# A change to a kernel

A Trainium2 kernel in raw Bass. Each change is traced through the code before it is run; then its result is given, and at the end why.

## The inputs

From the reference program:

~~~python
kernel_name = 'mk_xattn_seq_d1_seqx_r4_860e7f'
~~~

The reference program's inputs, by name, type and shape:

~~~text
x: float32 [8, 256, 320]
ctx_2048: float32 [8, 120, 512]
fside_Bx4x4_0: float32 [8, 4, 4]
L0_xattn_w_q: float32 [320, 320]
L0_xattn_w_k: float32 [512, 320]
L0_xattn_w_v: float32 [512, 320]
L0_xattn_w_k_ip: float32 [512, 320]
L0_xattn_w_v_ip: float32 [512, 320]
L0_xattn_w_out: float32 [320, 320]
L0_xattn_b_out: float32 [320]
~~~

## The kernel

This version passes the check below. Parts that the changes do not touch are left out, as marked.

~~~python
from contextlib import ExitStack
import concourse.bass as bass
from concourse import mybir
F32 = mybir.dt.float32
F32R = mybir.dt.float32r
ALU = mybir.AluOpType
ACT = mybir.ActivationFunctionType
X = mybir.AxisListType.X
P = 128
B, S, D, C = 8, 256, 320, 512
H, DH = 20, 16
TEXT, IP = 112, 8
KEYS = TEXT + IP
BOX = IP // 2
GRID = 16
PAIRS = H // 2
QT = S // P
CC = C // P
XC = 3
DP = XC * P
GROUP = 4
GROUPS = H // GROUP
HPC = P // DH
SCALE = float(DH) ** -0.5
NEG = -10000.0 / SCALE
STACK = 3 * 32
SHIFT = 4
IDENT = 0
XG = IDENT + P
YG = XG + 1
NEG_SECOND = YG + QT
NEG_LOWER = NEG_SECOND + 1
SHIFT_ROWS = NEG_LOWER + 1
SUM_COLS = SHIFT_ROWS + 2
BLOCK = SUM_COLS + 3 * 32
CONSTS = BLOCK + DP
# ... lines 37 to 58 left out
def build(nc, xT, x, ctxT, ctx_ipT, bbox, wq, wk, wv, wk_ip, wv_ip, w_out, b_out, consts, out):
    ctx = ExitStack()
    with ctx:
        def sb(name, shape, dt=F32):
            return ctx.enter_context(nc.sbuf_tensor(name, shape, dt))
        def sem(name):
            return ctx.enter_context(nc.semaphore(name))
        k_dram = nc.dram_tensor("k_dram", (2, PAIRS, 2, DH, B, KEYS), F32, kind="Internal").ap()
        vip_dram = nc.dram_tensor("vip_dram", (IP, B, DP), F32, kind="Internal").ap()
        q_dram = nc.dram_tensor("q_dram", (2, 2, DP // 32, 32, S), F32, kind="Internal").ap()
        shift_dram = nc.dram_tensor("shift_dram", (2, 2, PAIRS, S), F32, kind="Internal").ap()
        con = sb("con", [P, CONSTS])
        ident = con[:, IDENT:IDENT + P]
# ... lines 72 to 78 left out
        vr = ctx_hl[:, 0, 0:B * DP].bitcast(F32).rearrange("p (b n) -> p b n", b=B)
# ... lines 80 to 88 left out
        ot, oi, on = (late[:, n * XC * S:(n + 1) * XC * S].rearrange("p (c n) -> p c n", c=XC) for n in range(3))
# ... lines 90 to 107 left out
        ks = [sb("ks0", [P, PAIRS, 2, KEYS], F32R),
              key_w_flat[:, 0:PAIRS * 2 * KEYS].rearrange("p (a s n) -> p a s n", a=PAIRS, s=2)]
# ... lines 110 to 114 left out
        ipe = sb("ipe", [P, QT, H, IP])
        ipm = sb("ipm", [P, QT, H])
        ipz = sb("ipz", [P, QT, H])
        ipr = sb("ipr", [P, QT, H])
        ipp = sb("ipp", [P, QT, XC * HPC, IP])
        pip = sb("pip", [P, XC, S], F32R)
        vipn = sb("vipn", [B * IP, DP])
        vm = sb("vm", [P, DP])
        vip_h, vip_l = (sb(n, [P, DP], F32R) for n in ("vip_h", "vip_l"))
        on_h, on_l = (ctx_hl[:, 1, n * XC * S:(n + 1) * XC * S].rearrange("p (c n) -> p c n", c=XC) for n in range(2))
        log_z = sb("log_z", [P, 2, S])
        zr = sb("zr", [P, S])
        xb = sb("xb", [P, QT, D])
        bank = [ctx.enter_context(nc.psum_tensor(f"bank{i}", [P, 512], F32)) for i in range(8)]
# ... lines 129 to 131 left out
        spare = bank[6:8]
# ... lines 133 to 139 left out
        zeroed, ones_set, mask_ready, mask_step = (sem(n) for n in ("zeroed", "ones_set", "mask_ready", "mask_step"))
# ... lines 141 to 146 left out
        a_ready, a_max, a_used = sem("a_ready"), sem("a_max"), sem("a_used")
        shift_ready, sh_done, sl_done, shift_in = (sem(n) for n in ("shift_ready", "sh_done", "sl_done", "shift_in"))
        shift_stored = sem("shift_stored")
        ipm_done, ipd_done, ipe_done, ipz_done, ipr_done, ipp_done = (
            sem(n) for n in ("ipm_done", "ipd_done", "ipe_done", "ipz_done", "ipr_done", "ipp_done"))
        ipt_ready, pih_done, pil_done = sem("ipt_ready"), sem("pih_done"), sem("pil_done")
        vm_done, viph_done, vip_done = sem("vm_done"), sem("viph_done"), sem("vip_done")
        oip_ready, oi_done = sem("oip_ready"), sem("oi_done")
        b_ready, p_done, z_ready, oz_ready = (sem(n) for n in ("b_ready", "p_done", "z_ready", "oz_ready"))
        log_done, seed_done, zr_done, rz_done = (sem(n) for n in ("log_done", "seed_done", "zr_done", "rz_done"))
# ... lines 157 to 164 left out
        K_SPLIT = len(splits)
        splits.append((wq_in, 16, wq_h[:], wq_l[:], w_raw[:, 0, 0:XC, :]))
        Q_SPLIT = len(splits)
        splits.append((wv_in, 16, wv_h[:], wv_l[:], w_raw[:, 1, :, 0:D]))
        V_SPLIT = len(splits)
        splits.append((vip_w_in, 16, wkip_h[:], wkip_l[:], ctx_raw[:, :, 0:DP]))
        VIP_SPLIT = len(splits)
# ... lines 172 to 174 left out
        def chunk_heads(c):
            if c < 2:
                return [(j, 4 * c + j, ab, ab) for ab in range(2) for j in range(4)]
            return [(j, 8 + j // 2, j % 2, 2) for j in range(4)]
        def exists(b):
            return not isinstance(b, int) or 0 <= b < B
        def b_banks(b):
            return b_bank if exists(b + 1) else b_bank + a_bank
        def sums_apart(b, c):
            return not exists(b + 1) and c > 0
        def sums(b, k, c):
            return a_bank[c - 1][:, 0:S] if sums_apart(b, c) else oz_bank[(k + c) % 2][:, S:2 * S]
        def ip_bank(b, k, part):
            return oz_bank[(k + part) % 2] if exists(b + 2) else spare[part]
        def every_step(engine, step):
            step(0, 0)
            with engine.Fori(0, (B - 4) // 2) as i:
                step(2 * i + 1, 1)
                step(2 * i + 2, 0)
            for b in range(B - 3, B):
                step(b, b % 2)
        block = ctx.enter_context(nc.Block())
        @block.sync
        def _(sp):
# ... lines 199 to 215 left out
            def keys(c, k, blk):
                for ab in range(2):
                    r = 32 * blk + DH * ab
                    sp.dma_start(ks[k][r:r + DH, :, ab, :].bitcast(F32),
                                 k_dram[blk % 2, :, ab, :, c, :].rearrange("p d n -> d p n")).then_inc(ks_in, 16)
            def store_queries(c, k):
                if not (isinstance(c, int) and c < 2):
                    sp.wait_ge(qs_in, 16 * 3 * (c - 1))
                for part, (done, tile) in enumerate(((qh_done, q_h), (ql_done, q_l))):
                    sp.wait_ge(done, 2 * (c + 1))
                    sp.dma_start(q_dram[k, part].rearrange("(m j) r n -> (j r) m n", m=XC),
                                 tile[:].bitcast(F32)).then_inc(q_stored, 16)
            def queries(c, k):
                sp.wait_ge(q_stored, 16 * 2 * (c + 1))
                for blk, part in enumerate((0, 0, 1)):
                    sp.dma_start(qs[k][32 * blk:32 * blk + 32, :, :].bitcast(F32),
                                 q_dram[k, part, 0:PAIRS].rearrange("a r n -> r a n")).then_inc(qs_in, 16)
            def store_shifts(c):
                if not (isinstance(c, int) and c == 0):
                    sp.wait_ge(shift_in, 16 * c)
                sp.wait_ge(sh_done, c + 1)
                sp.wait_ge(sl_done, c + 1)
                sp.dma_start(shift_dram.rearrange("s a p n -> (a p) s n"),
                             shift[:].bitcast(F32)).then_inc(shift_stored, 16)
            def shifts(c, k):
                sp.wait_ge(shift_stored, 16 * (c + 1))
                sp.dma_start(qs[k][STACK:STACK + SHIFT, :, :].bitcast(F32),
                             shift_dram.rearrange("s a p n -> (s a) p n")).then_inc(shift_in, 16)
            def store(b):
                sp.wait_ge(y_done, QT * (b + 1))
                sp.dma_start(out[b].rearrange("(t p) d -> p t d", p=P), y[:]).then_inc(y_stored, 16)
            def residual(b):
                if not (isinstance(b, int) and b == 0):
                    sp.wait_ge(xb_done, b)
                sp.dma_start(x_res[:], x[b].rearrange("(t p) d -> p t d", p=P)).then_inc(xres_in, 16)
            def load_x(c):
                sp.wait_ge(xl_done, 2 * c)
                sp.wait_ge(xh_done, c)
                sp.dma_start(x_raw[:], xT[c]).then_inc(x_in, 16)
# ... lines 255 to 278 left out
            def store_keys(m, batches):
                n = min(P, D - m * P)
                for part, tile in enumerate((kc_h[m], kc_l[m])):
                    sp.dma_start(k_dram[part].rearrange("p a d b n -> (p a d) b n")[m * P:m * P + n, batches],
                                 tile[0:n, batches].bitcast(F32)).then_inc(k_stored, 16)
            for m in range(XC):
                sp.wait_ge(kh_done, 2 * m + 3)
                sp.wait_ge(kl_done, 2 * m + 3)
                store_keys(m, slice(0, 2))
            store_queries(0, 0)
            sp.wait_ge(zeroed, 4)
            sp.wait_ge(k_stored, 16 * 2 * XC)
            for blk in range(3):
                keys(0, 0, blk)
            queries(0, 0)
            store_keys(0, slice(2, B))
            sp.wait_ge(zeroed, 5)
            sp.wait_ge(ks_in, 16 * 6)
            for blk in range(3):
                keys(1, 1, blk)
# ... lines 299 to 306 left out
            def load_vr(batches, loaded):
                for n in range(2):
                    sp.dma_start(vr[64 * n:64 * n + 64, batches],
                                 vip_dram[:, batches].unsqueeze(0).to_broadcast([HPC, IP, batches.stop - batches.start, DP])
                                 ).then_inc(loaded, 16)
# ... lines 312 to 323 left out
        def _(pe):
            def three(out_ap, products, start=True, stop=True):
                for n, (lhsT, rhs) in enumerate(products):
                    mm = pe.matmul(out_ap, lhsT, rhs, start=start and n == 0, stop=stop and n == len(products) - 1)
                return mm
            def image_keys():
                pe.wait_ge(high, K_SPLIT)
                pe.wait_ge(low, K_SPLIT)
                for m in range(XC):
                    mm = three(spare[0][:, 64 * m:64 * m + 64],
                               [(w[:, j, m * P:(m + 1) * P], t[:, j, 0:B * IP]) for j in range(CC)
                                for w, t in ((wkip_h, cip_h), (wkip_h, cip_l), (wkip_l, cip_h))])
                mm.then_inc(k_ready, 1)
# ... lines 337 to 350 left out
            def image_values():
                pe.wait_ge(high, VIP_SPLIT)
                pe.wait_ge(low, VIP_SPLIT)
                three(spare[1][:, 0:DP],
                      [(t[:, j, :], w[:, j, :]) for j in range(CC)
                       for t, w in ((cip_h, wvip_h), (cip_h, wvip_l), (cip_l, wvip_h))]).then_inc(vipn_ready, 1)
            def project_q(c):
                pe.wait_ge(xh_done, c + 1)
                pe.wait_ge(xl_done, 2 * (c + 1))
                for m in range(XC):
                    cols = slice(m * P, (m + 1) * P)
                    prods = [(w[:, j, cols], t[:, j, :]) for j in range(2)
                             for w, t in ((wq_h, x_h), (wq_h, x_l), (wq_l, x_h))]
                    prods += [(wq_h[:, 2, cols], x_l[:, 2, :]), (wq_l[:, 2, cols], x_l[:, 2, :])]
                    mm = three(spare[m // 2][:, S * (m % 2):S * (m % 2) + S], prods)
                    if m:
                        mm.then_inc(q_ready, 1)
            def project_v(b):
                if b >= 4:
                    pe.wait_ge(va_done, b - 3)
                n = slice(b * TEXT, (b + 1) * TEXT)
                three(v_bank[b % 4][0:TEXT, 0:D],
                      [(t[:, j, n], w[:, j, :]) for j in range(CC)
                       for t, w in ((ctx_h, wv_h), (ctx_h, wv_l), (ctx_l, wv_h))]).then_inc(va_ready, 1)
            def score_a(c, k, n):
# ... lines 376 to 381 left out
                for p in range(2):
                    mm = pe.matmul(a_bank[n % 2][:, 2 * KEYS * p:2 * KEYS * (p + 1)],
                                   qs[k][0:STACK, 2 * g + p, t * P:(t + 1) * P],
                                   ks[k][0:STACK, 2 * g + p, :, :].rearrange("p a n -> p (a n)"),
                                   start=True, stop=True)
                mm.then_inc(a_ready, 1)
            def transpose_max(c):
                pe.wait_ge(a_max, 2 * GROUPS * (c + 1))
                for t in range(QT):
                    mm = pe.transpose(spare[1][0:H, t * P:(t + 1) * P], negmax[:, t].rearrange("p a n -> p (a n)"), ident)
                mm.then_inc(shift_ready, 1)
            def score_b(b, k, p):
                if p == 0:
                    pe.wait_ge(shift_in, 16 * (b + 1))
                banks = b_banks(b)
                if p >= len(banks):
                    pe.wait_ge(p_done, PAIRS * b + p + 1 - len(banks))
                elif p < 2 and not (isinstance(b, int) and b == 0):
                    pe.wait_ge(p_done, PAIRS * b + p - 1)
                for ab in range(2):
                    mm = pe.matmul(banks[p % len(banks)][0:TEXT, S * ab:S * ab + S],
                                   ks[k][0:STACK + SHIFT, p, ab, 0:TEXT],
                                   qs[k][0:STACK + SHIFT, p, :], start=True, stop=True)
                mm.then_inc(b_ready, 1)
            def transpose_ip(b, k, part):
                if part == 0:
                    pe.wait_ge(con_in, 16)
                    pe.wait_ge(ipp_done, b + 1)
                for c in (2,) if part == 0 else (0, 1):
                    for t in range(QT):
                        at = S * (c % 2) + t * P
                        mm = pe.transpose(ip_bank(b, k, part)[0:HPC * IP, at:at + P],
                                          ipp[:, t, HPC * c:HPC * (c + 1), :].rearrange("p h n -> p (h n)"), ident)
                mm.then_inc(ipt_ready, 1)
            def image_out(b, part):
                if part == 0:
                    pe.wait_ge(pih_done, 2 * (b + 1))
                    pe.wait_ge(pil_done, 2 * (b + 1))
                    pe.wait_ge(vip_done, b + 1)
                for c in (0, 1) if part == 0 else (2,):
                    cols = slice(c * P, (c + 1) * P)
                    mm = three(spare[1 - part][:, S * (c % 2):S * (c % 2) + S],
                               [(w[:, cols], pip[:, c, :]) for w in (vip_h, vip_l)])
                mm.then_inc(oip_ready, 1)
            def text_out(b, k, c):
                pe.wait_ge(p_done, PAIRS * b + (4, 8, 10)[c])
                if c == 0:
                    pe.wait_ge(v_done, b + 1)
                if c < 2 and exists(b + 2):
                    pe.wait_ge(pil_done, 2 * b + c + 1)
                if c == 2 or not (isinstance(b, int) and b == 0):
                    pe.wait_ge(ot_done, XC * b + c - 1)
                heads = chunk_heads(c)
                for n, (j, p, ab, _) in enumerate(heads):
                    mm = pe.matmul(oz_bank[(k + c) % 2][32 * j:32 * j + 32, 0:S], v[k][:, 2 * p + ab, :],
                                   probs[:, p, S * ab:S * ab + S],
                                   start=n < 4, stop=n >= len(heads) - 4, skip_group_check=True)
                if sums_apart(b, c):
                    mm.then_inc(oz_ready, 1)
            def text_sums(b, k, c):
                apart = sums_apart(b, c)
                if apart:
                    pe.wait_ge(p_done, PAIRS * b + (4, 8, 10)[c])
                heads = chunk_heads(c)
                for n, (j, p, ab, cols) in enumerate(heads):
                    mm = pe.matmul(sums(b, k, c)[32 * j:32 * j + 32, :],
                                   con[0:TEXT, SUM_COLS + 32 * cols:SUM_COLS + 32 * cols + 32],
                                   probs[:, p, S * ab:S * ab + S],
                                   start=apart and n < 4, stop=n >= len(heads) - 4, skip_group_check=True)
                mm.then_inc(z_ready if apart else oz_ready, 1)
            def project_out(b, t, chunks=range(XC)):
                q = slice(t * P, (t + 1) * P)
                for j in chunks:
                    if t == 0:
                        pe.wait_ge(onh_done, XC * b + j + 1)
                        pe.wait_ge(onl_done, XC * b + j + 1)
                    prods = (((on_h, wo_h), (on_h, wo_l), (on_l, wo_h)) if j < XC - 1 else
                             ((on_l, wo_h), (on_l, wo_l)))
                    mm = three(spare[t][:, 0:D], [(o[:, j, q], w[:, j, :]) for o, w in prods],
                               start=j == 0, stop=j == XC - 1)
                if j == XC - 1:
                    mm.then_inc(out_ready, 1)
            def step(b, k):
# ... lines 465 to 471 left out
                def more_a(n):
                    for _ in range(n):
                        score_a(c, 1 - k, a.pop(0))
                def both(p):
                    more_a(1)
                    score_b(b, k, p)
# ... lines 478 to 519 left out
                both(6)
                if exists(b + 2):
                    pe.wait_ge(ql_done, 2 * (b + 3))
                image_out(b, 0)
                both(7)
                image_out(b, 1)
                both(8)
                both(9)
                pe.wait_ge(oi_done, 2 * b + 1)
                transpose_max(c)
                if exists(b - 1):
                    pe.wait_ge(oi_done, 2 * b + 2)
                    project_out(b - 1, 0)
                    pe.wait_ge(sl_done, c + 1)
# ... lines 534 to 537 left out
            def last_step(b, k):
                score_b(b, k, 4)
                score_b(b, k, 5)
                text_out(b, k, 0)
                score_b(b, k, 6)
                score_b(b, k, 7)
                text_sums(b, k, 0)
                score_b(b, k, 8)
                pe.wait_ge(pil_done, 2 * (b + 1))
                project_out(b - 1, 0)
                score_b(b, k, 9)
                project_out(b - 1, 1)
                text_sums(b, k, 1)
                pe.wait_ge(y_done, QT * b)
                image_out(b, 0)
                image_out(b, 1)
                text_out(b, k, 1)
                text_sums(b, k, 2)
                text_out(b, k, 2)
# ... lines 557 to 586 left out
        def _(act):
            copy = nc.scalar.copy
            nc.scalar.preload_act_table_set("natural_log_exp_and_others")
            def split(n):
                loaded, count, hi, _, raw = splits[n]
                act.wait_ge(loaded, count)
                copy(hi, raw).then_inc(high, 1)
            def split_x(c):
                act.wait_ge(x_in, 16 * (c + 1))
                copy(x_h[:], x_raw[:]).then_inc(xh_done, 1)
# ... lines 597 to 613 left out
            def high_q(c, part):
                act.wait_ge(q_ready, 2 * c + part + 1)
                if part == 0 and not (isinstance(c, int) and c == 0):
                    act.wait_ge(q_stored, 32 * c)
                if part == 0:
                    copy(q_h[:, 0:2, :], spare[0][:].rearrange("p (m n) -> p m n", m=2)).then_inc(qh_done, 1)
                else:
                    copy(q_h[:, 2, :], spare[1][:, 0:S]).then_inc(qh_done, 1)
            def values(c, k):
                if not (isinstance(c, int) and c < 2):
                    act.wait_ge(oz_ready, XC * (c - 1))
                src = v_all[:, c]
                copy(v[k][:, 0:16:2, 0:DH], src[:, 0:16:2, :])
                copy(v[k][:, 1:16:2, DH:32], src[:, 1:16:2, :])
                copy(v[k][:, 16:H, 0:DH], src[:, 16:H, :])
                copy(v[k][:, 16:H, DH:32], src[:, 16:H, :]).then_inc(v_done, 1)
            def high_shift(c):
                act.wait_ge(shift_ready, c + 1)
                if not (isinstance(c, int) and c == 0):
                    act.wait_ge(shift_stored, 16 * c)
                copy(shift[:, 0], spare[1][0:H, 0:S]).then_inc(sh_done, 1)
            def image_exp(c):
                act.wait_ge(ipd_done, c + 1)
                if not (isinstance(c, int) and c == 0):
                    act.wait_ge(ipp_done, c)
                nc.scalar.activation(ipe[:], ipd[:], ACT.Exp, scale=SCALE).then_inc(ipe_done, 1)
            def probabilities(b, p):
                act.wait_ge(b_ready, PAIRS * b + p + 1)
                if p in (0, 4, 8) and not (isinstance(b, int) and b == 0):
                    act.wait_ge(oz_ready, XC * (b - 1) + p // 4 + 1)
                nc.scalar.activation(probs[:, p, :], b_banks(b)[p % len(b_banks(b))][0:TEXT, :], ACT.Exp,
                                     scale=SCALE).then_inc(p_done, 1)
            def high_ip(b, k, part):
                act.wait_ge(ipt_ready, 2 * b + part + 1)
                if part == 0:
                    if not (isinstance(b, int) and b == 0):
                        act.wait_ge(oip_ready, 2 * b)
                    copy(pip[0:64, 2, :], ip_bank(b, k, 0)[0:64, 0:S]).then_inc(pih_done, 1)
                else:
                    copy(pip[0:64, 0:2, :],
                         ip_bank(b, k, 1)[0:64, :].rearrange("p (m n) -> p m n", m=2)).then_inc(pih_done, 1)
            def image_part(b, part):
                act.wait_ge(oip_ready, 2 * b + part + 1)
                if part == 0:
                    if not (isinstance(b, int) and b == 0):
                        act.wait_ge(on_done, XC * b)
                    copy(oi[:, 0:2, :], spare[1][:].rearrange("p (m n) -> p m n", m=2)).then_inc(oi_done, 1)
                else:
                    copy(oi[:, 2, :], spare[0][:, 0:S]).then_inc(oi_done, 1)
            def high_out(b, c):
                act.wait_ge(on_done, XC * b + c + 1)
                if c == 0 and not (isinstance(b, int) and b == 0):
                    act.wait_ge(out_ready, QT * b)
                copy(on_h[:, c, :], on[:, c, :]).then_inc(onh_done, 1)
            def seed(b, k, c):
                turn = (k + c) % 2
# ... lines 670 to 680 left out
            def step(b, k):
# ... lines 682 to 690 left out
                if not exists(c):
                    last_step(b, k)
                    return
                high_ip(b, k, 0)
                high_ip(b, k, 1)
                if not exists(b - 1):
                    probabilities(b, 0)
                    probabilities(b, 1)
# ... lines 699 to 722 left out
            def last_step(b, k):
                probabilities(b, 2)
                probabilities(b, 3)
                high_out(b - 1, 1)
                high_ip(b, k, 0)
                high_ip(b, k, 1)
                high_out(b - 1, 2)
                probabilities(b, 4)
                probabilities(b, 5)
                probabilities(b, 6)
                seed(b, k, 0)
                probabilities(b, 7)
                probabilities(b, 8)
                probabilities(b, 9)
                seed(b, k, 1)
                image_part(b, 0)
                image_part(b, 1)
                seed(b, k, 2)
                for chunk in range(XC):
                    high_out(b, chunk)
            def copy_v(b):
                act.wait_ge(va_ready, b + 1)
                copy(v_all[:, b], v_bank[b % 4][0:TEXT, 0:D].rearrange("p (h d) -> p h d", h=H)).then_inc(va_done, 1)
            high_q(0, 0)
            high_q(0, 1)
# ... lines 748 to 753 left out
            act.wait_ge(vipn_ready, 1)
            copy(vipn[:], spare[1][0:B * IP, 0:DP]).then_inc(vipn_done, 1)
            copy_v(3)
            high_q(1, 0)
# ... lines 758 to 760 left out
            act.wait_ge(q_ready, 4)
            split_x(2)
            act.wait_ge(va_done, B)
            act.wait_ge(zeroed, 4)
            values(0, 0)
            high_shift(0)
            image_exp(0)
            every_step(act, step)
        @block.vector
        def _(dve):
            sub = lambda o, a, b: nc.vector.tensor_tensor(o, a, b, ALU.subtract)
            def split_x(c):
                dve.wait_ge(xh_done, c + 1)
                nc.vector.scalar_tensor_tensor(x_l[:, 2, :], x_h[:, 2, :], con[:, NEG_LOWER:NEG_LOWER + 1],
                                               x_raw[:, 2, :], ALU.mult, ALU.add).then_inc(xl_done, 1)
            def split(n):
                _, _, hi, lo, raw = splits[n]
                dve.wait_ge(high, n + 1)
                sub(lo, raw, hi).then_inc(low, 1)
            for n in range(K_SPLIT):
                split(n)
# ... lines 782 to 785 left out
            def chained(ins):
                nonlocal steps
                steps += 1
                ins.then_inc(mask_step, 1)
                dve.wait_ge(mask_step, steps)
# ... lines 791 to 816 left out
            def low_q(c, part):
                dve.wait_ge(qh_done, 2 * c + part + 1)
                if part == 0:
                    sub(q_l[:, 0:2, :], spare[0][:].rearrange("p (m n) -> p m n", m=2), q_h[:, 0:2, :]).then_inc(ql_done, 1)
                else:
                    sub(q_l[:, 2, :], spare[1][:, 0:S], q_h[:, 2, :]).then_inc(ql_done, 1)
            def read_a(c, n):
# ... lines 824 to 830 left out
                nc.vector.tensor_reduce(negmax[:, t, :, 2 * g:2 * g + 2].rearrange("p a q -> p q a"),
                                        s[:, :, 0:TEXT].rearrange("p (q a) n -> p q a n", a=2), X, ALU.max,
                                        negate=True).then_inc(a_max, 1)
                nc.vector.tensor_tensor(ips[:, t, heads, :], s[:, :, TEXT:KEYS],
                                        mask[:, t, c, :].unsqueeze(1).to_broadcast([P, GROUP, IP]),
                                        ALU.add).then_inc(a_used, 1)
            def image_max(c):
                dve.wait_ge(a_used, 2 * GROUPS * (c + 1))
                nc.vector.tensor_reduce(ipm[:], ips[:], X, ALU.max).then_inc(ipm_done, 1)
            def low_shift(c):
                dve.wait_ge(sh_done, c + 1)
                sub(shift[:, 1], spare[1][0:H, 0:S], shift[:, 0]).then_inc(sl_done, 1)
            def image_sum(c):
                dve.wait_ge(ipe_done, c + 1)
                nc.vector.tensor_reduce(ipz[:], ipe[:], X, ALU.add).then_inc(ipz_done, 1)
                dve.wait_ge(ipz_done, c + 1)
                if not (isinstance(c, int) and c == 0):
                    dve.wait_ge(ipp_done, c)
                nc.vector.reciprocal(ipr[:], ipz[:]).then_inc(ipr_done, 1)
            def low_ip(b, k, part):
                dve.wait_ge(pih_done, 2 * b + part + 1)
                if part == 0:
                    sub(pip[64:P, 2, :], ip_bank(b, k, 0)[0:64, 0:S], pip[0:64, 2, :]).then_inc(pil_done, 1)
                else:
                    sub(pip[64:P, 0:2, :], ip_bank(b, k, 1)[0:64, :].rearrange("p (m n) -> p m n", m=2),
                        pip[0:64, 0:2, :]).then_inc(pil_done, 1)
            def normalise(b, k, c):
                dve.wait_ge(seed_done, XC * b + c + 1)
                r, turn = XC * b + c, (k + c) % 2
                nc.vector.tensor_tensor(zr[:], sums(b, k, c), rz[:, turn, :], ALU.mult).then_inc(zr_done, 1)
                dve.wait_ge(zr_done, r + 1)
                nc.vector.scalar_tensor_tensor(rz[:, turn, :], zr[:], -2.0, rz[:, turn, :],
                                               ALU.add, ALU.mult).then_inc(rz_done, 1)
                dve.wait_ge(rz_done, r + 1)
                if c == 0 and not (isinstance(b, int) and b == 0):
                    dve.wait_ge(on_done, XC * b)
                dve.wait_ge(oz_ready, r + 1)
                nc.vector.scalar_tensor_tensor(ot[:, c, :], oz_bank[turn][:, 0:S], -1.0, rz[:, turn, :],
                                               ALU.mult, ALU.mult).then_inc(ot_done, 1)
            def add_image(b, c):
                dve.wait_ge(ot_done, XC * b + c + 1)
                dve.wait_ge(oi_done, 2 * b + 1 + c // 2)
                nc.vector.tensor_tensor(on[:, c, :], ot[:, c, :], oi[:, c, :], ALU.add).then_inc(on_done, 1)
            def low_out(b, c):
                dve.wait_ge(onh_done, XC * b + c + 1)
                sub(on_l[:, c, :], on[:, c, :], on_h[:, c, :]).then_inc(onl_done, 1)
            def last_chunk_out(b):
                dve.wait_ge(onh_done, XC * (b + 1))
                if not (isinstance(b, int) and b == 0):
                    dve.wait_ge(out_ready, QT * b)
                nc.vector.scalar_tensor_tensor(on_l[:, 2, :], on_h[:, 2, :], con[:, NEG_SECOND:NEG_SECOND + 1],
                                               on[:, 2, :], ALU.mult, ALU.add).then_inc(onl_done, 1)
            def add_residual(b, t):
                dve.wait_ge(out_ready, QT * b + t + 1)
                if t == 0:
                    dve.wait_ge(xb_done, b + 1)
                    if not (isinstance(b, int) and b == 0):
                        dve.wait_ge(y_stored, 16 * b)
                nc.vector.tensor_tensor(y[:, t, :], spare[t][:, 0:D], xb[:, t, :], ALU.add).then_inc(y_done, 1)
            def step(b, k):
                c = b + 1
                reads = [n for n in range(2 * GROUPS) if exists(c)]
                def some_a(n):
                    for _ in range(n):
                        if reads:
                            read_a(c, reads.pop(0))
                if not exists(c):
                    dve.wait_ge(on_done, XC * (b - 1) + 2)
                    add_image(b - 1, 2)
                some_a(2)
                low_ip(b, k, 0)
                some_a(1)
                low_ip(b, k, 1)
                some_a(1)
                if exists(b + 2):
                    low_q(b + 2, 0)
                    low_q(b + 2, 1)
# ... lines 908 to 932 left out
                    normalise(b, k, 2)
                    add_image(b, 2)
            def ones(k):
                dve.wait_ge(zeroed, k + 4)
                for ab in range(2):
                    nc.vector.tensor_copy(
                        ks[k][STACK:STACK + SHIFT, :, ab, :],
                        con[STACK:STACK + SHIFT, SHIFT_ROWS + ab:SHIFT_ROWS + ab + 1].unsqueeze(2)
                        .to_broadcast([SHIFT, PAIRS, KEYS])).then_inc(ones_set, 1)
            low_q(0, 0)
            low_q(0, 1)
# ... lines 944 to 959 left out
        @block.gpsimd
        def _(pool):
            sub = lambda o, a, b: nc.gpsimd.tensor_tensor(o, a, b, ALU.subtract)
            for tile in (v[0], v[1], ipp, ks[0]):
                nc.gpsimd.memset(tile[:].bitcast(F32) if tile is ks[0] else tile[:], 0.0).then_inc(zeroed, 1)
            def split_x(c):
                pool.wait_ge(xh_done, c + 1)
                sub(x_l[:, 0:2, :], x_raw[:, 0:2, :], x_h[:, 0:2, :]).then_inc(xl_done, 1)
            def image_values(c):
                pool.wait_ge(vr_first_in if isinstance(c, int) and c == 0 else vr_in, 32)
                if not (isinstance(c, int) and c == 0):
                    pool.wait_ge(vip_done, c)
                nc.gpsimd.tensor_tensor(vm[:], vr[:, c], con[:, BLOCK:BLOCK + DP], ALU.mult).then_inc(vm_done, 1)
                if not (isinstance(c, int) and c == 0):
                    pool.wait_ge(oip_ready, 2 * c)
                pool.wait_ge(vm_done, c + 1)
                nc.gpsimd.tensor_tensor(vip_h[:], vm[:], con[:, BLOCK:BLOCK + DP], ALU.mult).then_inc(viph_done, 1)
                pool.wait_ge(viph_done, c + 1)
                sub(vip_l[:], vm[:], vip_h[:]).then_inc(vip_done, 1)
            def image_shift(c):
                pool.wait_ge(ipm_done, c + 1)
                if not (isinstance(c, int) and c == 0):
                    pool.wait_ge(ipe_done, c)
                nc.gpsimd.tensor_tensor(ipd[:], ips[:], ipm[:].unsqueeze(3).to_broadcast([P, QT, H, IP]),
                                        ALU.subtract).then_inc(ipd_done, 1)
            def image_norm(c):
                pool.wait_ge(ipr_done, c + 1)
                if not (isinstance(c, int) and c == 0):
                    pool.wait_ge(ipt_ready, 2 * c)
                nc.gpsimd.tensor_tensor(ipp[:, :, 0:H, :], ipe[:], ipr[:].unsqueeze(3).to_broadcast([P, QT, H, IP]),
                                        ALU.mult).then_inc(ipp_done, 1)
            def residual(b):
                pool.wait_ge(xres_in, 16 * (b + 1))
                if not (isinstance(b, int) and b == 0):
                    pool.wait_ge(y_done, QT * b)
                else:
                    pool.wait_ge(bias_in, 16)
                nc.gpsimd.tensor_tensor(xb[:], x_res[:], bias[:].unsqueeze(1).to_broadcast([P, QT, D]),
                                        ALU.add).then_inc(xb_done, 1)
            def output(b, c):
                pool.wait_ge(ot_done, XC * b + c + 1)
                pool.wait_ge(oi_done, 2 * b + 1 + c // 2)
                if c == 0 and not (isinstance(b, int) and b == 0):
                    pool.wait_ge(onl_done, XC * b)
                nc.gpsimd.tensor_tensor(on[:, c, :], ot[:, c, :], oi[:, c, :], ALU.add).then_inc(on_done, 1)
                if c < 2:
                    pool.wait_ge(onh_done, XC * b + c + 1)
                    sub(on_l[:, c, :], on[:, c, :], on_h[:, c, :]).then_inc(onl_done, 1)
            def step(b, k):
                if exists(b + 3):
                    split_x(b + 3)
                if exists(b + 1):
                    image_values(b + 1)
                    image_shift(b + 1)
                    output(b, 0)
                    image_norm(b + 1)
                    output(b, 1)
                    if exists(b + 2):
                        output(b, 2)
                residual(b)
            split_x(0)
            pool.wait_ge(k_ready, 7)
            nc.gpsimd.memset(ks[1][:].bitcast(F32), 0.0).then_inc(zeroed, 1)
            split_x(1)
            split_x(2)
            image_shift(0)
            image_norm(0)
            image_values(0)
            every_step(pool, step)
def kernel(x, ctx_2048, fside_Bx4x4_0, L0_xattn_w_q, L0_xattn_w_k, L0_xattn_w_v, L0_xattn_w_k_ip,
           L0_xattn_w_v_ip, L0_xattn_w_out, L0_xattn_b_out):
    import numpy as np
    import concourse.bacc as bacc
    from concourse.bass_utils import run_bass_kernel_spmd
    x, ctx_all, box = (np.ascontiguousarray(a) for a in (x, ctx_2048, fside_Bx4x4_0))
    wq, wk, wv, wk_ip, wv_ip, w_out, b_out = (np.ascontiguousarray(a) for a in (
        L0_xattn_w_q, L0_xattn_w_k, L0_xattn_w_v, L0_xattn_w_k_ip, L0_xattn_w_v_ip, L0_xattn_w_out, L0_xattn_b_out))
    def by_chunk(rows):
        return np.ascontiguousarray(rows.reshape(-1, P, rows.shape[1]).transpose(1, 0, 2))
    def padded(w):
        return np.pad(w, ((0, 0), (0, DP - D)))
    rows = np.r_[0:D, 2 * P:D]
    out_rows = np.r_[0:2 * P, np.concatenate([np.r_[h * DH:(h + 1) * DH, h * DH:(h + 1) * DH] for h in range(16, H)])]
    xT = x.transpose(0, 2, 1)[:, rows, :].reshape(B, XC, P, S).transpose(0, 2, 1, 3)
    arrays = {
        "xT": xT,
        "x": x,
        "ctxT": by_chunk(ctx_all[:, :TEXT].reshape(B * TEXT, C).T),
        "ctx_ipT": by_chunk(np.tile(ctx_all[:, TEXT:].transpose(2, 1, 0).reshape(C, IP * B), (1, 2))),
        "bbox": box.reshape(B * BOX * 4),
        "wq": by_chunk(padded(wq)[rows]),
        "wk": by_chunk(padded(wk)),
        "wv": by_chunk(wv),
        "wk_ip": by_chunk(padded(wk_ip)),
        "wv_ip": by_chunk(wv_ip[:, out_rows]),
        "w_out": by_chunk(w_out[out_rows]),
        "b_out": b_out,
        "consts": constants(),
    }
    nc = bacc.Bacc("TRN2", target_bir_lowering=False, num_devices=1)
    args = []
    for name, a in arrays.items():
        arrays[name] = a = np.ascontiguousarray(a)
        args.append(nc.dram_tensor(name, a.shape, mybir.dt.from_np(a.dtype), kind="ExternalInput").ap())
    args.append(nc.dram_tensor("out", (B, S, D), F32, kind="ExternalOutput").ap())
    build(nc, *args)
    r = run_bass_kernel_spmd(nc, [arrays], core_ids=[0])
    return r.results[0]["out"]
~~~

## The check

Each version is built for the chip and then run in the instruction-level simulator with its race detector on. The run must end, and the outputs must be finite and agree with the reference within bounds. A version can fail by a data race, a semaphore race, a deadlock, NaN or inf, wrong values, a read of memory that it has not written, or a refusal by the build. The simulator fills memory that was never written with NaN and refuses most reads of bytes that still belong to an earlier tile. The race detector takes semaphore waits and drains, with what follows from them, as order. Queue order serves between TensorE's matmuls and transposes, except in the row-tile case below; on another engine it does not order a compute instruction's write after an earlier compute instruction's read, whatever the distance. It also counts as data races, when nothing orders them, two engines on one PSUM bank and 32-partition quadrant, reads included; two matmuls from different row tiles of one tiling mode into one bank and quadrant; and two Pool instructions in which different Q7 cores both read or both write the same 16 partitions, the cores being counted from each operand's start partition. A wait on an engine's compute instruction covers its earlier compute instructions. Most reads of SBUF or PSUM bytes last written under another tensor's name are refused, padding included.

## Change 1, to the kernel above

~~~diff
--- before.py
+++ after.py
@@ -116,11 +116,10 @@
         ipm = sb("ipm", [P, QT, H])
         ipz = sb("ipz", [P, QT, H])
         ipr = sb("ipr", [P, QT, H])
-        ipp = sb("ipp", [P, QT, XC * HPC, IP])
-        pip = sb("pip", [P, XC, S], F32R)
+        ipp = sb("ipp", [P, QT, H, IP])
+        pip = sb("pip", [P, 2, S])
         vipn = sb("vipn", [B * IP, DP])
-        vm = sb("vm", [P, DP])
-        vip_h, vip_l = (sb(n, [P, DP], F32R) for n in ("vip_h", "vip_l"))
+        vm = [sb(f"vm{n}", [P, DP]) for n in range(2)]
         on_h, on_l = (ctx_hl[:, 1, n * XC * S:(n + 1) * XC * S].rearrange("p (c n) -> p c n", c=XC) for n in range(2))
         log_z = sb("log_z", [P, 2, S])
         zr = sb("zr", [P, S])
@@ -149,8 +148,7 @@
         shift_stored = sem("shift_stored")
         ipm_done, ipd_done, ipe_done, ipz_done, ipr_done, ipp_done = (
             sem(n) for n in ("ipm_done", "ipd_done", "ipe_done", "ipz_done", "ipr_done", "ipp_done"))
-        ipt_ready, pih_done, pil_done = sem("ipt_ready"), sem("pih_done"), sem("pil_done")
-        vm_done, viph_done, vip_done = sem("vm_done"), sem("viph_done"), sem("vip_done")
+        ipt_ready, pip_done, vm_done = sem("ipt_ready"), sem("pip_done"), sem("vm_done")
         oip_ready, oi_done = sem("oip_ready"), sem("oi_done")
         b_ready, p_done, z_ready, oz_ready = (sem(n) for n in ("b_ready", "p_done", "z_ready", "oz_ready"))
         log_done, seed_done, zr_done, rz_done = (sem(n) for n in ("log_done", "seed_done", "zr_done", "rz_done"))
@@ -286,13 +284,13 @@
                 sp.wait_ge(kl_done, 2 * m + 3)
                 store_keys(m, slice(0, 2))
             store_queries(0, 0)
-            sp.wait_ge(zeroed, 4)
+            sp.wait_ge(zeroed, 3)
             sp.wait_ge(k_stored, 16 * 2 * XC)
             for blk in range(3):
                 keys(0, 0, blk)
             queries(0, 0)
             store_keys(0, slice(2, B))
-            sp.wait_ge(zeroed, 5)
+            sp.wait_ge(zeroed, 4)
             sp.wait_ge(ks_in, 16 * 6)
             for blk in range(3):
                 keys(1, 1, blk)
@@ -407,28 +405,27 @@
                 if part == 0:
                     pe.wait_ge(con_in, 16)
                     pe.wait_ge(ipp_done, b + 1)
-                for c in (2,) if part == 0 else (0, 1):
-                    for t in range(QT):
-                        at = S * (c % 2) + t * P
-                        mm = pe.transpose(ip_bank(b, k, part)[0:HPC * IP, at:at + P],
-                                          ipp[:, t, HPC * c:HPC * (c + 1), :].rearrange("p h n -> p (h n)"), ident)
+                h0, rows = ((0, P), (16, 32))[part]
+                for t in range(QT):
+                    mm = pe.transpose(ip_bank(b, k, part)[0:rows, t * P:(t + 1) * P],
+                                      ipp[:, t, h0:h0 + rows // IP, :].rearrange("p h n -> p (h n)"), ident)
                 mm.then_inc(ipt_ready, 1)
-            def image_out(b, part):
+            def image_out(b, k, part):
                 if part == 0:
-                    pe.wait_ge(pih_done, 2 * (b + 1))
-                    pe.wait_ge(pil_done, 2 * (b + 1))
-                    pe.wait_ge(vip_done, b + 1)
-                for c in (0, 1) if part == 0 else (2,):
-                    cols = slice(c * P, (c + 1) * P)
-                    mm = three(spare[1 - part][:, S * (c % 2):S * (c % 2) + S],
-                               [(w[:, cols], pip[:, c, :]) for w in (vip_h, vip_l)])
+                    pe.wait_ge(pip_done, 2 * (b + 1))
+                    pe.wait_ge(vm_done, b + 1)
+                    pe.matmul(spare[1][:, 0:S], vm[k][0:64, 0:P], pip[0:64, 0, :], start=True, stop=True)
+                    mm = pe.matmul(spare[0][:, 0:S], vm[k][64:P, P:2 * P], pip[64:P, 0, :], start=True, stop=True)
+                else:
+                    mm = pe.matmul(spare[0][:, S:2 * S], vm[k][0:32, 2 * P:3 * P], pip[0:32, 1, :],
+                                   start=True, stop=True)
                 mm.then_inc(oip_ready, 1)
             def text_out(b, k, c):
                 pe.wait_ge(p_done, PAIRS * b + (4, 8, 10)[c])
                 if c == 0:
                     pe.wait_ge(v_done, b + 1)
                 if c < 2 and exists(b + 2):
-                    pe.wait_ge(pil_done, 2 * b + c + 1)
+                    pe.wait_ge(pip_done, 2 * b + c + 1)
                 if c == 2 or not (isinstance(b, int) and b == 0):
                     pe.wait_ge(ot_done, XC * b + c - 1)
                 heads = chunk_heads(c)
@@ -520,9 +517,9 @@
                 both(6)
                 if exists(b + 2):
                     pe.wait_ge(ql_done, 2 * (b + 3))
-                image_out(b, 0)
+                image_out(b, k, 0)
                 both(7)
-                image_out(b, 1)
+                image_out(b, k, 1)
                 both(8)
                 both(9)
                 pe.wait_ge(oi_done, 2 * b + 1)
@@ -543,14 +540,14 @@
                 score_b(b, k, 7)
                 text_sums(b, k, 0)
                 score_b(b, k, 8)
-                pe.wait_ge(pil_done, 2 * (b + 1))
+                pe.wait_ge(pip_done, 2 * (b + 1))
                 project_out(b - 1, 0)
                 score_b(b, k, 9)
                 project_out(b - 1, 1)
                 text_sums(b, k, 1)
                 pe.wait_ge(y_done, QT * b)
-                image_out(b, 0)
-                image_out(b, 1)
+                image_out(b, k, 0)
+                image_out(b, k, 1)
                 text_out(b, k, 1)
                 text_sums(b, k, 2)
                 text_out(b, k, 2)
@@ -643,23 +640,20 @@
                     act.wait_ge(oz_ready, XC * (b - 1) + p // 4 + 1)
                 nc.scalar.activation(probs[:, p, :], b_banks(b)[p % len(b_banks(b))][0:TEXT, :], ACT.Exp,
                                      scale=SCALE).then_inc(p_done, 1)
-            def high_ip(b, k, part):
+            def copy_ip(b, k, part):
                 act.wait_ge(ipt_ready, 2 * b + part + 1)
-                if part == 0:
-                    if not (isinstance(b, int) and b == 0):
-                        act.wait_ge(oip_ready, 2 * b)
-                    copy(pip[0:64, 2, :], ip_bank(b, k, 0)[0:64, 0:S]).then_inc(pih_done, 1)
-                else:
-                    copy(pip[0:64, 0:2, :],
-                         ip_bank(b, k, 1)[0:64, :].rearrange("p (m n) -> p m n", m=2)).then_inc(pih_done, 1)
+                if part == 0 and not (isinstance(b, int) and b == 0):
+                    act.wait_ge(oip_ready, 2 * b)
+                rows = (P, 32)[part]
+                copy(pip[0:rows, part, :], ip_bank(b, k, part)[0:rows, 0:S]).then_inc(pip_done, 1)
             def image_part(b, part):
                 act.wait_ge(oip_ready, 2 * b + part + 1)
                 if part == 0:
                     if not (isinstance(b, int) and b == 0):
                         act.wait_ge(on_done, XC * b)
-                    copy(oi[:, 0:2, :], spare[1][:].rearrange("p (m n) -> p m n", m=2)).then_inc(oi_done, 1)
+                    copy(oi[:, 0, :], spare[1][:, 0:S]).then_inc(oi_done, 1)
                 else:
-                    copy(oi[:, 2, :], spare[0][:, 0:S]).then_inc(oi_done, 1)
+                    copy(oi[:, 1:XC, :], spare[0][:].rearrange("p (m n) -> p m n", m=2)).then_inc(oi_done, 1)
             def high_out(b, c):
                 act.wait_ge(on_done, XC * b + c + 1)
                 if c == 0 and not (isinstance(b, int) and b == 0):
@@ -691,8 +685,8 @@
                 if not exists(c):
                     last_step(b, k)
                     return
-                high_ip(b, k, 0)
-                high_ip(b, k, 1)
+                copy_ip(b, k, 0)
+                copy_ip(b, k, 1)
                 if not exists(b - 1):
                     probabilities(b, 0)
                     probabilities(b, 1)
@@ -724,8 +718,8 @@
                 probabilities(b, 2)
                 probabilities(b, 3)
                 high_out(b - 1, 1)
-                high_ip(b, k, 0)
-                high_ip(b, k, 1)
+                copy_ip(b, k, 0)
+                copy_ip(b, k, 1)
                 high_out(b - 1, 2)
                 probabilities(b, 4)
                 probabilities(b, 5)
@@ -761,7 +755,7 @@
             act.wait_ge(q_ready, 4)
             split_x(2)
             act.wait_ge(va_done, B)
-            act.wait_ge(zeroed, 4)
+            act.wait_ge(zeroed, 3)
             values(0, 0)
             high_shift(0)
             image_exp(0)
@@ -847,13 +841,6 @@
                 if not (isinstance(c, int) and c == 0):
                     dve.wait_ge(ipp_done, c)
                 nc.vector.reciprocal(ipr[:], ipz[:]).then_inc(ipr_done, 1)
-            def low_ip(b, k, part):
-                dve.wait_ge(pih_done, 2 * b + part + 1)
-                if part == 0:
-                    sub(pip[64:P, 2, :], ip_bank(b, k, 0)[0:64, 0:S], pip[0:64, 2, :]).then_inc(pil_done, 1)
-                else:
-                    sub(pip[64:P, 0:2, :], ip_bank(b, k, 1)[0:64, :].rearrange("p (m n) -> p m n", m=2),
-                        pip[0:64, 0:2, :]).then_inc(pil_done, 1)
             def normalise(b, k, c):
                 dve.wait_ge(seed_done, XC * b + c + 1)
                 r, turn = XC * b + c, (k + c) % 2
@@ -869,7 +856,7 @@
                                                ALU.mult, ALU.mult).then_inc(ot_done, 1)
             def add_image(b, c):
                 dve.wait_ge(ot_done, XC * b + c + 1)
-                dve.wait_ge(oi_done, 2 * b + 1 + c // 2)
+                dve.wait_ge(oi_done, 2 * b + 1 + (c > 0))
                 nc.vector.tensor_tensor(on[:, c, :], ot[:, c, :], oi[:, c, :], ALU.add).then_inc(on_done, 1)
             def low_out(b, c):
                 dve.wait_ge(onh_done, XC * b + c + 1)
@@ -897,11 +884,7 @@
                 if not exists(c):
                     dve.wait_ge(on_done, XC * (b - 1) + 2)
                     add_image(b - 1, 2)
-                some_a(2)
-                low_ip(b, k, 0)
-                some_a(1)
-                low_ip(b, k, 1)
-                some_a(1)
+                some_a(4)
                 if exists(b + 2):
                     low_q(b + 2, 0)
                     low_q(b + 2, 1)
@@ -933,7 +916,7 @@
                     normalise(b, k, 2)
                     add_image(b, 2)
             def ones(k):
-                dve.wait_ge(zeroed, k + 4)
+                dve.wait_ge(zeroed, k + 3)
                 for ab in range(2):
                     nc.vector.tensor_copy(
                         ks[k][STACK:STACK + SHIFT, :, ab, :],
@@ -960,22 +943,16 @@
         @block.gpsimd
         def _(pool):
             sub = lambda o, a, b: nc.gpsimd.tensor_tensor(o, a, b, ALU.subtract)
-            for tile in (v[0], v[1], ipp, ks[0]):
+            for tile in (v[0], v[1], ks[0]):
                 nc.gpsimd.memset(tile[:].bitcast(F32) if tile is ks[0] else tile[:], 0.0).then_inc(zeroed, 1)
             def split_x(c):
                 pool.wait_ge(xh_done, c + 1)
                 sub(x_l[:, 0:2, :], x_raw[:, 0:2, :], x_h[:, 0:2, :]).then_inc(xl_done, 1)
-            def image_values(c):
+            def image_values(c, k):
                 pool.wait_ge(vr_first_in if isinstance(c, int) and c == 0 else vr_in, 32)
-                if not (isinstance(c, int) and c == 0):
-                    pool.wait_ge(vip_done, c)
-                nc.gpsimd.tensor_tensor(vm[:], vr[:, c], con[:, BLOCK:BLOCK + DP], ALU.mult).then_inc(vm_done, 1)
-                if not (isinstance(c, int) and c == 0):
-                    pool.wait_ge(oip_ready, 2 * c)
-                pool.wait_ge(vm_done, c + 1)
-                nc.gpsimd.tensor_tensor(vip_h[:], vm[:], con[:, BLOCK:BLOCK + DP], ALU.mult).then_inc(viph_done, 1)
-                pool.wait_ge(viph_done, c + 1)
-                sub(vip_l[:], vm[:], vip_h[:]).then_inc(vip_done, 1)
+                if not (isinstance(c, int) and c < 2):
+                    pool.wait_ge(oip_ready, 2 * (c - 1))
+                nc.gpsimd.tensor_tensor(vm[k][:], vr[:, c], con[:, BLOCK:BLOCK + DP], ALU.mult).then_inc(vm_done, 1)
             def image_shift(c):
                 pool.wait_ge(ipm_done, c + 1)
                 if not (isinstance(c, int) and c == 0):
@@ -986,7 +963,7 @@
                 pool.wait_ge(ipr_done, c + 1)
                 if not (isinstance(c, int) and c == 0):
                     pool.wait_ge(ipt_ready, 2 * c)
-                nc.gpsimd.tensor_tensor(ipp[:, :, 0:H, :], ipe[:], ipr[:].unsqueeze(3).to_broadcast([P, QT, H, IP]),
+                nc.gpsimd.tensor_tensor(ipp[:], ipe[:], ipr[:].unsqueeze(3).to_broadcast([P, QT, H, IP]),
                                         ALU.mult).then_inc(ipp_done, 1)
             def residual(b):
                 pool.wait_ge(xres_in, 16 * (b + 1))
@@ -998,7 +975,7 @@
                                         ALU.add).then_inc(xb_done, 1)
             def output(b, c):
                 pool.wait_ge(ot_done, XC * b + c + 1)
-                pool.wait_ge(oi_done, 2 * b + 1 + c // 2)
+                pool.wait_ge(oi_done, 2 * b + 1 + (c > 0))
                 if c == 0 and not (isinstance(b, int) and b == 0):
                     pool.wait_ge(onl_done, XC * b)
                 nc.gpsimd.tensor_tensor(on[:, c, :], ot[:, c, :], oi[:, c, :], ALU.add).then_inc(on_done, 1)
@@ -1009,7 +986,7 @@
                 if exists(b + 3):
                     split_x(b + 3)
                 if exists(b + 1):
-                    image_values(b + 1)
+                    image_values(b + 1, 1 - k)
                     image_shift(b + 1)
                     output(b, 0)
                     image_norm(b + 1)
@@ -1024,7 +1001,7 @@
             split_x(2)
             image_shift(0)
             image_norm(0)
-            image_values(0)
+            image_values(0, 0)
             every_step(pool, step)
 def kernel(x, ctx_2048, fside_Bx4x4_0, L0_xattn_w_q, L0_xattn_w_k, L0_xattn_w_v, L0_xattn_w_k_ip,
            L0_xattn_w_v_ip, L0_xattn_w_out, L0_xattn_b_out):
~~~

### Trace

1. Hunks in diff order:
   - Buffers: `ipp` 24→20 heads; `pip` becomes `[P, 2, S]` F32; `vm` becomes two F32 tiles; `vip_h`, `vip_l` go.
   - Semaphores: `pip_done` replaces `pih_done`/`pil_done`; `viph_done`, `vip_done` go.
   - sync: `zeroed` waits 4→3 and 5→4.
   - PE: `transpose_ip` writes 128 then 32 rows; `image_out` becomes three fp32 matmuls into `spare[1]` and both halves of `spare[0]`; `text_out`, `step` and `last_step` follow.
   - ACT: `copy_ip`, `image_part`, `zeroed` 3.
   - DVE: `low_ip` removed; `add_image` threshold; `ones` waits `k + 3`.
   - Pool: no `ipp` memset; `image_values` is one multiply into `vm[k]`; `image_norm` and `output` adapt.

2. Do the `zeroed` counts still name the right tiles? Pool now increments for `v[0]`, `v[1]`, `ks[0]` (1, 2, 3), then `ks[1]` (4). `keys(0,0,...)` waits 3, `keys(1,1,...)` waits 4, `ones(0)` waits 3, `ones(1)` waits 4, and `values(0,0)` waits 3. Each matches, with one incrementing engine.

3. Is any `ipp` byte read unwritten without the memset? `image_norm` writes `ipp[:]`, all 20 heads. Part 0 transposes heads 0:16, 128 columns; part 1 heads 16:20, 32 columns. PE waits `ipp_done, b + 1`. Rewriting waits `ipt_ready, 2 * c`, which is both parts of the previous batch. Every byte read has a writer.

4. Shapes of `copy_ip`: part 0 reads `[0:128, 0:S]` into `pip[0:128, 0, :]`, part 1 `[0:32, 0:S]` into `pip[0:32, 1, :]`. The transposes fill columns 0:128 and 128:256 of those rows. `image_out` reads `pip[0:64,0]`, `pip[64:P,0]`, `pip[0:32,1]`, all written. Rows 32:128 of part 1 stay unwritten and unread. Reuse: `copy_ip(b,0)` waits `oip_ready, 2 * b`, so for b = 1 both image products of batch 0 have ended; part 1 follows on ACT behind that wait.

5. Do the values match? Partition 8·h + n of `pip[:,0]` holds head h = 0..15, so rows 64:128 are heads 8..15, which belong to columns P:2P. `vr` carries the same eight replicas in both 64-row halves. The BLOCK values are in `constants`, left out. The old product paired `pip[0:64]` high and `pip[64:P]` low with one `vip` tile; a correct old sum needed both halves of the mask alike. Old `vip_h + vip_l` equals `vm`, so `vm` is already the masked value. Row 64 + 8j + n then holds head 8 + j in chunk 1, and rows 0:32 hold heads 16..19 in chunk 2; the dropped rows 32:64 met zero padding. fp32 operands replace the rounded pairs, so precision does not depend on a split any more.

6. Output placement: chunk 0 in `spare[1][:, 0:S]`, chunk 1 in `spare[0][:, 0:S]`, chunk 2 in `spare[0][:, S:2S]`. `image_part` copies `oi[:, 0]`, then `oi[:, 1:XC]` from `spare[0]` as two slabs. The waits become `2*b + 1 + (c > 0)`: c = 1 and 2 need the second copy, c = 0 the first. That agrees. The second `start=True` in `spare[0]` clears written bits, not data, as the Trainium skill's PSUM page says, and chunk 1 is already complete.

7. `spare[0]` is now written one part earlier. Is a former reader unfinished? For b ≤ 5, `ql_done, 2 * (b + 3)` stands before `image_out` and covers the query reads of both banks. For b = 6 the transposes sit in `spare`, and `pip_done` ≥ 14 covers both copies. For b = 7, `y_done, QT * b` = 14 and `pip_done` ≥ 16 cover the residual reads and copies. Afterwards `transpose_max` writes `spare[1]` behind `oi_done` 2b+1, and `project_out(b-1,0)` writes `spare[0]` behind 2b+2. While ACT reads `spare[1]`, part 1 writes `spare[0]`, another bank. No reader is left.

8. Row tiles: K = 64 at partition 0 goes to `spare[1]`, K = 64 at 64 goes to `spare[0]`. These may overlap, and their banks differ. Chunk 2 uses K = 32 at 0 into `spare[0]`, directly after part 0 in `last_step`. Is that the forbidden pair? The check names different row tiles of one tiling mode; here one is a 64-row tile and the other a 32-row tile, and their columns are disjoint. The stated rule does not cover it, though it is the closest approach in the change. One increment on the second matmul covers the first: the Trainium skill's TensorE page says matmuls end in program order across tiles. Starts 0 and 64 are legal row positions.

9. `oz_bank` now takes part 0 on four quadrants instead of two. Could quadrants 2 and 3 meet an unordered access? `normalise` reads, and `text_out` and `text_sums` write, all 128 partitions, so whatever ordered quadrant 0 orders the others. The waits in front of `transpose_ip` are left out. `text_out` c = 0 waits `pip_done` 2b+1 for `oz_bank[k]`, and c = 1 waits 2b+2 for the other. No DVE reader of these banks remains from `low_ip`.

10. `vm` reuse: `image_values(c, 1 - k)` uses `vm[c % 2]`. c = 0, 1 need no wait. c = 2 waits `oip_ready` 2, batch 0 done with `vm[0]`; c = 7 waits 12, batch 5 done with `vm[1]`. PE waits `vm_done, b + 1` before reading. `vm0` and `vm1` are written under those names.

11. Removed waits. Pool no longer waits for `oip_ready, 2 * c`, so it runs ahead. `image_shift` has `ipm_done` and `ipe_done`; `image_norm` has `ipr_done` and `ipt_ready`; `output` has `ot_done`, `oi_done`, `onl_done`, and its `on_l` write follows `onh_done`, where `high_out` waited `out_ready, QT * b`. `split_x` stands before the removed wait. `residual` has `y_done`. All own their order.

12. DVE loses the wait on `pih_done`. `image_sum` rewriting `ipz` follows `ipe_done`, which follows `ipp_done` and so the earlier reciprocal. `low_shift` follows `sh_done`, `low_q` follows `qh_done`, and `normalise` follows ACT's `seed_done`. The body of `read_a` is partly left out, but two of its calls already preceded `low_ip`, and the previous `image_sum` orders the `ips` reuse through `ipd_done`.

13. Deadlock? In step b the chain is `ipp` (Pool step b−1) → transposes → `copy_ip` → `image_out` → `image_part` → `output`. `vm` for b comes from Pool step b−1, which waits only on `image_out(b−2)`. The edges moved are looser than before, and no cycle forms.

14. Space: `ipp`, `pip` and the `vip` tiles shrink by more than the second `vm` adds. The riskiest new access is the 32-row matmul beside the 64-row one in `spare[0]`, closed by the "one tiling mode" wording and disjoint columns; the reuse of `vm` closes on `oip_ready, 2 * (c - 1)`. No fault was found on the printed lines, so the forecast is that this version passes.

Verdict before the run: it passes the check (chance of passing: 80 in 100).

### Result

The version passed the check. It also gave the right result on a Trainium2 chip.

## Why change 1 passed

A near version failed with a data race:

~~~text
PsumBankConflict: PSUM bank conflict (core 0): PE WRITE(bank7) and the earlier Activation READ(bank7) both use PSUM bank 7, partitions 0-31, and nothing orders them: the earlier instruction is Activation instruction #66 and engine PE is only synchronized with Activation instructions through #65.
Prior Instruction I-1964 : ACT TensorCopy wait:S[oip_ready]>=2 out=[dt.float32@late_set+768:[[4096, 128], [512, 2], [1, 256]]] in=[dt.float32@bank7_set:[[512, 128], [1, 512]]]  update:S[oi_done]++1
[cut]
~~~

From that version to this one:

~~~diff
--- before.py
+++ after.py
@@ -418,5 +418,5 @@
                     mm = pe.matmul(spare[0][:, 0:S], vm[k][64:P, P:2 * P], pip[64:P, 0, :], start=True, stop=True)
                 else:
-                    mm = pe.matmul(spare[1][:, S:2 * S], vm[k][0:32, 2 * P:3 * P], pip[0:32, 1, :],
+                    mm = pe.matmul(spare[0][:, S:2 * S], vm[k][0:32, 2 * P:3 * P], pip[0:32, 1, :],
                                    start=True, stop=True)
                 mm.then_inc(oip_ready, 1)
@@ -652,7 +652,7 @@
                     if not (isinstance(b, int) and b == 0):
                         act.wait_ge(on_done, XC * b)
-                    copy(oi[:, 1, :], spare[0][:, 0:S]).then_inc(oi_done, 1)
+                    copy(oi[:, 0, :], spare[1][:, 0:S]).then_inc(oi_done, 1)
                 else:
-                    copy(oi[:, 0:XC:2, :], spare[1][:].rearrange("p (m n) -> p m n", m=2)).then_inc(oi_done, 1)
+                    copy(oi[:, 1:XC, :], spare[0][:].rearrange("p (m n) -> p m n", m=2)).then_inc(oi_done, 1)
             def high_out(b, c):
                 act.wait_ge(on_done, XC * b + c + 1)
@@ -857,5 +857,5 @@
             def add_image(b, c):
                 dve.wait_ge(ot_done, XC * b + c + 1)
-                dve.wait_ge(oi_done, 2 * b + 1 + (c != 1))
+                dve.wait_ge(oi_done, 2 * b + 1 + (c > 0))
                 nc.vector.tensor_tensor(on[:, c, :], ot[:, c, :], oi[:, c, :], ALU.add).then_inc(on_done, 1)
             def low_out(b, c):
@@ -976,5 +976,5 @@
             def output(b, c):
                 pool.wait_ge(ot_done, XC * b + c + 1)
-                pool.wait_ge(oi_done, 2 * b + 1 + (c != 1))
+                pool.wait_ge(oi_done, 2 * b + 1 + (c > 0))
                 if c == 0 and not (isinstance(b, int) and b == 0):
                     pool.wait_ge(onl_done, XC * b)
~~~

The easiest break was at `transpose_max(c)`, which writes `spare[1]`, bank 7, rows 0 to 19, behind its own `a_max` wait, which DVE raises, and `pe.wait_ge(oi_done, 2 * b + 1)`. That last wait covers the first image copy of a batch, not the second. Here the first copy is `copy(oi[:, 0, :], spare[1][:, 0:S])`, so it covers the last image read of bank 7. The second copy reads `spare[0]`, and `project_out(b - 1, 0)` waits `2 * b + 2` before writing there. The kernel before change 1 also emptied `spare[1]` first.

The near version put chunk 2 into `spare[1][:, S:2 * S]`, so its second copy read all of bank 7. The message shows that copy: `oip_ready` >= 2, hence b = 0, part 1, and it raises `oi_done` to 2. PE was ordered only through Activation #65, the read was #66. The PE write is not named; it is likely `transpose_max`, which waits for 1 and writes within partitions 0-31.

The rule is in the check and the message: two engines on one bank and 32-partition quadrant need order, reads included. The Trainium skill's PSUM page states the same hazard for the chip. The near version on a chip: not run.

The trace in hindsight. Step 7 decided it: "`transpose_max` writes `spare[1]` behind `oi_done` 2b+1", and the first copy is now the one that reads `spare[1]`.

Step 14 is false in "closed by" with "disjoint columns": the rule counts bank and quadrant, and both matmuls write all four quadrants of one bank. Step 13 is false in "waits only on `image_out(b−2)`": `image_values` also waits `vr_in` 32. Its "The edges moved are looser than before" is false too: for c = 1, `add_image` and `output` waited `oi_done` 2b+1 before and now wait 2b+2, though no cycle comes of it. Step 11's "`split_x` stands before the removed wait" holds within one trip only; the next trip's `split_x` came after it.

Steps 5, 9 and 12 rested partly on left-out lines, as did step 7's "No reader is left" for b = 6. The pass settles the mask values and, for the checker, the 64-row and 32-row tiles in `spare[0]`.

To carry over. When a change moves matmul outputs between PSUM banks, check for each bank's next writer that its semaphore threshold covers the last copy reading that bank, not merely the first copy of the batch.
